# A change to a kernel

A Trainium2 kernel in raw Bass. Each change is traced through the code before it is run; then its result is given, and at the end why.

## The inputs

From the reference program:

~~~python
kernel_name = 'mk_gnn_preln_d1_gnn_r8_93fdd7'
_drawn_inputs = setup_inputs
def setup_inputs(seed: int=0):
    np.random.seed(seed)
    _w = jnp.asarray
    def _rec_inputs():
        import jax
        import jax.numpy as jnp
        _gk = jax.random.key(seed)
        x = -0.000202 + 1 * jax.random.normal(jax.random.fold_in(_gk, 1), (6250, 128), jnp.float32)
        _s = jax.random.randint(jax.random.fold_in(_gk, 2), (100000,), 0, 6250, jnp.int32)
        _d = jax.random.randint(jax.random.fold_in(_gk, 3), (100000,), 0, 6250, jnp.int32)
        _loop = jnp.arange(6250, dtype=jnp.int32)
        src = jnp.concatenate([_s, _d, _loop])
        dst = jnp.concatenate([_d, _s, _loop])
        _o = jnp.argsort(dst, stable=True)
        src = src[_o]
        dst = dst[_o]
        edge_type_3 = jax.random.randint(jax.random.fold_in(_gk, 12), (206250,), 0, 3, jnp.int32)
        node_type_3 = jax.random.randint(jax.random.fold_in(_gk, 13), (6250,), 0, 3, jnp.int32)
        return (x, src, dst, edge_type_3, node_type_3)
    x, src, dst, edge_type_3, node_type_3 = _rec_inputs()
    def _L0_gnn_setup():
        import jax, jax.numpy as jnp
        import numpy as np
        N_NODES = 6250
        N_EDGES = 100000
        D = 128
        T = 3
        NODE_IN = D + T * D
        key = jax.random.key(seed)
        ks = jax.random.split(key, 8)
        scale = 0.05
        return {'node_feature': jax.random.normal(ks[0], (N_NODES, D), jnp.float32), 'W_e': jax.random.normal(ks[1], (T, D, D), jnp.float32) * scale, 'b_e': jnp.zeros((T, D), jnp.float32), 'W_n': jax.random.normal(ks[2], (T, D, NODE_IN), jnp.float32) * scale, 'b_n': jnp.zeros((T, D), jnp.float32), 'edge_src': jax.random.randint(ks[3], (N_EDGES,), 0, N_NODES, jnp.int32), 'edge_dst': jax.random.randint(ks[4], (N_EDGES,), 0, N_NODES, jnp.int32), 'edge_type': jax.random.randint(ks[5], (N_EDGES,), 0, T, jnp.int32), 'node_type': jax.random.randint(ks[6], (N_NODES,), 0, T, jnp.int32)}
    _L0_gnn_all = _L0_gnn_setup()
    _L0_gnn_in = {k: v for k, v in _L0_gnn_all.items() if k in ('W_e', 'b_e', 'W_n', 'b_n')}
    del _L0_gnn_all
    return {'x': x, 'src': src, 'dst': dst, 'edge_type_3': edge_type_3, 'node_type_3': node_type_3, 'L0_gnn_W_e': _L0_gnn_in['W_e'], 'L0_gnn_b_e': _L0_gnn_in['b_e'], 'L0_gnn_W_n': _L0_gnn_in['W_n'], 'L0_gnn_b_n': _L0_gnn_in['b_n']}
def setup_inputs(seed=0):
    import zlib
    import numpy as np
    out = dict(_drawn_inputs(seed))
    spreads = {'L0_gnn_b_e': (0.0, 0.1), 'L0_gnn_b_n': (0.0, 0.1)}
    factors = {}
    for name, (base, spread) in spreads.items():
        noise = np.random.default_rng([zlib.crc32(name.encode()), seed]).standard_normal(out[name].shape)
        drawn = base * np.exp(spread * noise) if base else spread * noise
        out[name] = jnp.asarray(drawn.astype(out[name].dtype))
    for name, factor in factors.items():
        out[name] = (out[name] * factor).astype(out[name].dtype)
    return out
~~~

## The kernel

This version passes the check below. Parts that the changes do not touch are left out, as marked.

~~~python
import concourse.bass as bass
from concourse import mybir
from contextlib import ExitStack
F32 = mybir.dt.float32
I32 = mybir.dt.int32
BF16 = mybir.dt.bfloat16
F16 = mybir.dt.float16
ALU = mybir.AluOpType
ACT = mybir.ActivationFunctionType
AX_X = mybir.AxisListType.X
P = 128
T = 3
EPS = 1e-5
TPG = 4
GE = TPG * P
UN = 4
CHUNKS = (8, 24)
FAR = 1 << 20
PAD_TYPE = -8000000
BATCHES = 22
BG = 6
SLOTS = 6
OFF = (0, 3, 9, 11)
WID = (8, 8, 7, 9)
WS = 9
MID = 9
LEFT = 12
WG = 20
HB = 50
HH = HB // 2
HOTS = 3
MC = 7
SLOPE = 15.5
SLACK = 64
def build(nc, x, src, dst, etype, ntype, w_e, b_e, w_n, b_n, out):
    N, D = x.shape
    E = src.shape[0]
    NB = -(-N // P)
    NF = N // P
    NR = N - NF * P
    G = -(-E // GE)
    GF = E // GE
    ER = E - GF * GE
    GB = -(-G // P)
    TD = T * D
    ND = BATCHES * BG
    NS = G - ND
    GD = NS
    NQ = T * BATCHES
    NA = LEFT + NB * P + WG
    NP = D // P + T
    EW = GB * GE
    SB_ = -(-GD // P)
    DB = GD // P
    assert D == P and NR and ER and GF == G - 1 and GB == 4 and NB == MC * 7 and NB < HB
    assert 5 * EW <= T * NA and SLOTS >= GB and OFF[-1] + WS == WG and BG * WG <= 128 and T * HB * WS < 2048
    assert SLOPE * G * 1.0 <= N and DB >= 1
    table = nc.dram_tensor("message_table", [N, TD], F32, kind="Internal").ap()
    table_rows = table.rearrange("n (t d) -> (n t) d", t=T)
    D0, D1 = 1, NS - 4
    DENSE = [("build", k) for k in range(BG)]
    for q in range(1, NQ):
        for k in range(BG):
# ... lines 64 to 66 left out
    def pieces(s):
        if s < D0 or s > D1:
            return []
        n, m = len(DENSE), D1 - D0 + 1
        return DENSE[n * (s - D0) // m:n * (s - D0 + 1) // m]
    PROD_STEP = {i: s for s in range(NS) for kind, i in pieces(s) if kind == "prod"}
    LAST = [PROD_STEP[q * MC + MC - 1] for q in range(NQ)]
    def done_in(g):
        if g < GD:
            return g
        return LAST[NQ - BATCHES + (g - GD) // BG] + 3
    READY = [max(done_in(g) for g in range(G) if SLOPE * g - SLACK <= (i + 1) * P - 1) for i in range(NB)]
    ORDER = sorted(range(NB), key=lambda i: (READY[i], i))
    FIN = []
    for i in ORDER:
        FIN.append(max(READY[i] + 1, FIN[-1] + 2 if FIN else 0))
    STEPS = FIN[-1] + 2
    ADD_S, ADD_D, THROUGH = [], [], []
    n = 0
    for s in range(STEPS):
        if s < NS:
            n += 1
            ADD_S.append(n)
        for q in range(NQ):
            if LAST[q] + 3 == s:
                n += BG
                ADD_D.append(n)
        THROUGH.append(n)
    def sums_of(s):
        return [q for q in range(NQ) if LAST[q] + 1 == s]
    def turns_of(s):
        return [q for q in range(NQ) if LAST[q] + 2 == s]
    def adds_of(s):
        return [q for q in range(NQ) if LAST[q] + 3 == s]
    def fin_at(s):
        return [j for j in range(NB) if FIN[j] == s]
    def split_step(m):
        t, c = divmod(m, MC)
        return c // 2 if t == 0 else PROD_STEP[(t * BATCHES - 1) * MC + c] + 1
    SPLIT = [split_step(m) for m in range(T * MC)]
    def splits_at(s):
        return [m for m in range(T * MC) if SPLIT[m] == s]
    with ExitStack() as ctx:
        def sb(name, shape, dt=F32):
            return ctx.enter_context(nc.sbuf_tensor(name, shape, dt))
        def sem(name):
            return ctx.enter_context(nc.semaphore(name))
        acc = sb("acc", [P, T, NA])
# ... lines 115 to 119 left out
        def prep(a, k):
            return a[:, k * EW:(k + 1) * EW].rearrange("p (b j) -> p b j", b=GB)
# ... lines 122 to 129 left out
        AB = HB * BG * WG
        JW = HB * sum(WID)
        JAT = [HB * sum(WID[:u]) for u in range(TPG)]
# ... lines 133 to 136 left out
        xb = arena[:, 0:NB * D]
        wn_raw = arena[:, NB * D:NB * D + T * NP * D].rearrange("p (t i) -> p t i", t=T)
        lhot = sb("lhot", [P, HOTS, TPG, P], BF16)
        onehot = sb("onehot", [P, 4, TPG, T * WS])
        iota_w = sb("iota_w", [P, T * WS])
        iota_c = sb("iota_c", [P, 1])
        iota_j = {w: sb(f"iota_j{w}", [P, HB * w], F16) for w in sorted(set(WID))}
        iota_l = sb("iota_l", [P, P], F16)
        ident = sb("ident", [P, P])
# ... lines 146 to 148 left out
        all_ok = sb("all_ok", [P, 1])
        rest_row = sb("rest_row", [1, 1])
        idx = sb("idx", [P, NS, TPG], I32)
        key = sb("key", [P, GD, TPG])
        jkey = sb("jkey", [P, ND, TPG])
        lkey = sb("lkey", [P, ND, TPG])
        col_s = sb("col_s", [1, -(-GD // 4) * 4], I32)
# ... lines 156 to 158 left out
        bias = [spare[0:3, (1 + k) * TD:(2 + k) * TD] for k in range(2)]
# ... lines 160 to 165 left out
        wnT = sb("wnT", [P, NP, TD])
# ... lines 167 to 175 left out
        rstd = sb("rstd", [P, NB])
        nbias = sb("nbias", [P, NB])
        eps = sb("eps", [P, 1])
        zero = sb("zero", [P, 1])
        work = sb("work", [P, 4 * TD + 8 * D])
        msg = work[:, 0:4 * TD].rearrange("p (s t) -> p s t", s=4)
        h = work[:, 4 * TD:4 * TD + 4 * D].rearrange("p (s d) -> p s d", s=4)
        hT = work[:, 4 * TD + 4 * D:4 * TD + 8 * D].rearrange("p (s d) -> p s d", s=4)
        st = [work[:, a * MC * D:(a + 1) * MC * D].rearrange("p (h d) -> p h d", h=MC) for a in range(2)]
        h_own = work[:, 4 * TD + 4 * D:4 * TD + 6 * D].rearrange("p (s d) -> p s d", s=2)
        hT_own = work[:, 4 * TD + 6 * D:4 * TD + 8 * D].rearrange("p (s d) -> p s d", s=2)
        xr = sb("xr", [P, 4, D])
        slots = sb("slots", [BG * WG, 2, D])
        ps = [ctx.enter_context(nc.psum_tensor(f"ps{i}", [P, 512], F32)) for i in range(8)]
# ... lines 190 to 193 left out
        psS = ps[0]
        psB = ps[1:5]
        psQ = ps[5:7]
        psF = ps[7]
# ... lines 198 to 220 left out
        turn_t = sem("turn_t")
        turn_a = sem("turn_a")
        turn_d = sem("turn_d")
# ... lines 224 to 227 left out
        h_ok = sem("h_ok")
        h_t = sem("h_t")
        hT_ok = sem("hT_ok")
# ... lines 231 to 235 left out
        grp_mm = sem("grp_mm")
# ... lines 237 to 247 left out
        d_turn = sem("d_turn")
        x_ld = [sem(f"x_ld{i}") for i in range(4)]
        o_st = [sem(f"o_st{i}") for i in range(4)]
        own_h = sem("own_h")
        own_add = sem("own_add")
        own_t = sem("own_t")
        own_st = sem("own_st")
        fin_mm = sem("fin_mm")
        fin_part = sem("fin_part")
        fin_ok = sem("fin_ok")
# ... lines 258 to 268 left out
        fb_xh = sem("fb_xh")
        fb_t = sem("fb_t")
        fb_hT = sem("fb_hT")
# ... lines 272 to 281 left out
        ROWS_OUT = [16 * len(range(s, NB, UN)) for s in range(UN)]
        SETS = "AAADDDADAD"
        EDGE_LOADS = 3 * (GB + 1) + 1
        CUTS = (0,) + CHUNKS + (NB,)
        def blk(i):
            return slice(i * D, (i + 1) * D)
        def act_has(i):
            return i % 2 == 0 or i < CHUNKS[1] - 3
        def set_sem(m):
            e = SETS[m]
            return turn_a if e == "A" else turn_d, SETS[:m + 1].count(e)
        def span_of(b, a, z):
            return max(a, b * P), min(z, (b + 1) * P)
        block = ctx.enter_context(nc.Block())
        @block.sync
        def _(sp):
# ... lines 298 to 314 left out
            for i in range(NB):
                sp.wait_ge(tab_msg[i % UN], i // UN + 1)
                n = min(P, N - i * P)
                sp.dma_start(table[i * P:i * P + n, :], msg[0:n, i % UN, :]).then_inc(tab_out[i % UN], 16)
            for s in range(UN):
                sp.wait_ge(tab_out[s], ROWS_OUT[s])
            def load_planes(m):
                t, c = divmod(m, MC)
                if m == 0:
                    sp.wait_ge(ctl_ok, 1)
                if m >= 2:
                    sp.wait_ge(m_low, m - 1)
                full = min(MC, NF - c * MC)
                at = c * MC * P
                sp.dma_start(st[m % 2][:, 0:full, :], table[at:at + full * P, t * D:(t + 1) * D]
                             .rearrange("(h p) d -> p h d", p=P)).then_inc(m_in[m % 2], 16)
                if full < MC:
                    sp.dma_start(st[m % 2][0:NR, full, :], table[NF * P:N, t * D:(t + 1) * D]).then_inc(m_in[m % 2], 16)
            def load_x(j):
                i = ORDER[j]
                if j >= 4:
                    sp.wait_ge(o_st[j % 4], 16 * (j // 4))
                n = min(P, N - i * P)
                sp.dma_start(xr[0:n, j % 4, :], x[i * P:i * P + n, :]).then_inc(x_ld[j % 4], 16)
            def store(j):
                i = ORDER[j]
                sp.wait_ge(fin_ok, j + 1)
                n = min(P, N - i * P)
                sp.dma_start(out[i * P:i * P + n, :], xr[0:n, j % 4, :]).then_inc(o_st[j % 4], 16)
# ... lines 344 to 357 left out
        def _(pool):
# ... lines 359 to 372 left out
                          allow_small_or_imprecise_dtypes=True).then_inc(consts, 1)
            pool.iota(iota_l[:, :], [[1, P]], base=1, channel_multiplier=0,
                      allow_small_or_imprecise_dtypes=True).then_inc(consts, 1)
            pool.wait_ge(turn_a, 3)
            for s in range(UN):
                pool.wait_ge(tab_out[s], ROWS_OUT[s])
            for g in range(NS):
                if g >= SLOTS:
# ... lines 381 to 405 left out
        def _(pe):
            n = [0]
            def weight(a):
                if n[0] >= 2:
                    pe.wait_ge(w_c, n[0] - 1)
                pe.transpose(psT[n[0] % 2][:, 0:P], a, ident[:, :]).then_inc(w_t, 1)
                n[0] += 1
# ... lines 413 to 417 left out
            def tr(i):
                pe.wait_ge(h_ok, i + 1)
                pe.transpose(psT[i % 2][:, 0:P], h[:, i % UN, :], ident[:, :]).then_inc(h_t, 1)
            def mm(i):
                s = i % UN
                if i >= UN:
                    pe.wait_ge(tab_msg[s], i // UN)
                pe.matmul(psH[s][:, 0:TD], ones[:, :], be_3[:, :], start=True, stop=False)
                pe.wait_ge(hT_ok, i + 1)
                pe.matmul(psH[s][:, 0:TD], hT[:, s, :], weT[:, :], start=False, stop=True).then_inc(tab_mm, 1)
            def turn(m, cols):
                if m >= 2:
                    pe.wait_ge(*set_sem(m - 2))
                for u in range(TPG):
                    t = pe.transpose(psE[m % 2][:, u * P:(u + 1) * P], cols(u), ident[:, :])
                t.then_inc(turn_t, 1)
            def part(u):
                return slice(u * P, (u + 1) * P)
# ... lines 436 to 463 left out
            pe.wait_ge(ok_all, 1)
            pe.matmul(psF[0:1, 0:P], all_ok[:, 0:1], ident[:, :], start=True, stop=True).then_inc(ctl_t, 1)
            def gathered(s):
                pe.wait_ge(landed[s % SLOTS], 16 * TPG * (s // SLOTS + 1))
                pe.wait_ge(hot_ok, s + 1)
                if s >= 1:
                    pe.wait_ge(acc_add, ADD_S[s - 1])
                to = psS[:, 0:T * WG].rearrange("p (t w) -> p t w", t=T)
                for u in range(TPG):
                    m = pe.matmul(to[:, :, OFF[u]:OFF[u] + WS], rows[:, s % SLOTS, u, :],
                                  onehot[:, s % 4, u, :].rearrange("p (t w) -> p t w", t=T),
                                  start=(u == 0), stop=(u == TPG - 1), skip_group_check=True)
                m.then_inc(grp_mm, 1)
            def count(i):
                pe.wait_ge(dhot_ok, i + 1)
                for half in range(2):
                    m = 2 * i + half
                    if m >= 4:
                        pe.wait_ge(d_count, m - 3)
                    to = psB[m % 4][:, 0:HH * WG].rearrange("p (h w) -> p h w", w=WG)
                    for u in range(TPG):
                        a = JAT[u] + half * HH * WID[u]
                        t = pe.matmul(to[:, :, OFF[u]:OFF[u] + WID[u]], lhot[:, i % HOTS, u, 0:P],
                                      jhot[:, i % HOTS, a:a + HH * WID[u]],
                                      start=(u == 0), stop=(u == TPG - 1), skip_group_check=True)
                    t.then_inc(d_build, 1)
            def product(i):
                q, c = divmod(i, MC)
                if c == 0:
                    pe.wait_ge(d_count, 2 * BG * (q + 1))
                    if q >= 2:
                        pe.wait_ge(acc_add, ADD_D[q - 2])
                if q % BATCHES == 0:
                    pe.wait_ge(m_low, (q // BATCHES) * MC + c + 1)
                for e in range(MC):
                    m = pe.matmul(psQ[q % 2][0:BG * WG, 0:3 * D], counts[q % 2][:, c * MC + e, :],
                                  planes[:, c * MC + e, :, :].rearrange("p v d -> p (v d)"), start=(c + e == 0),
                                  stop=(c == MC - 1 and e == MC - 1))
                m.then_inc(d_prod, 1)
            def turn_slots(q):
                pe.wait_ge(d_sum, q + 1)
                pe.transpose(psQ[q % 2][:, 3 * D:3 * D + BG * WG], slots[:, q % 2, :],
                             ident[0:BG * WG, 0:BG * WG]).then_inc(d_turn, 1)
            def own_transpose(j):
                pe.wait_ge(own_h, j + 1)
                if j >= 1:
                    pe.wait_ge(fin_ok, j)
                pe.transpose(psF[:, TD:TD + P], h_own[:, j % 2, :], ident[:, :]).then_inc(own_t, 1)
            def finish(j):
                i = ORDER[j]
                pe.wait_ge(own_st, j + 1)
                pe.wait_ge(acc_add, THROUGH[READY[i]])
                pe.matmul(psF[:, 0:TD], ones[:, :], bn_3[:, :], start=True, stop=False)
                pe.matmul(psF[:, 0:TD], hT_own[:, j % 2, :], wnT[:, 0, :], start=False, stop=False)
                for t in range(T):
                    m = pe.matmul(psF[:, 0:TD], nodes[:, t, i * P:(i + 1) * P], wnT[:, 1 + t, :],
                                  start=False, stop=(t == T - 1))
                m.then_inc(fin_mm, 1)
            pe.wait_ge(w_c, n[0])
            pe.wait_ge(ctl_ok, 1)
            for s in range(STEPS):
                if s < NS:
                    gathered(s)
                for j in fin_at(s - 1):
                    finish(j)
                for j in fin_at(s):
                    own_transpose(j)
                for kind, i in pieces(s)[:1]:
                    if kind == "build":
                        count(i)
                    else:
                        product(i)
                for q in turns_of(s):
                    turn_slots(q)
                for kind, i in pieces(s)[1:]:
                    if kind == "build":
                        count(i)
                    else:
                        product(i)
            rest = pe.value_load(flag[0:1, 0:1], min_val=0, max_val=1)
            with pe.If(rest > 0):
                turns = pe.alloc_register("turns")
# ... lines 546 to 554 left out
                        m.then_inc(fb_mm, 1)
                with pe.Fori(0, NB) as i:
                    pe.wait_ge(fb_h, i + 1)
                    pe.transpose(psF[:, TD:TD + P], h_own[:, 0, :], ident[:, :]).then_inc(fb_t, 1)
                    pe.wait_ge(fb_hT, i + 1)
                    pe.matmul(psF[:, 0:TD], ones[:, :], bn_3[:, :], start=True, stop=False)
                    pe.matmul(psF[:, 0:TD], hT_own[:, 0, :], wnT[:, 0, :], start=False, stop=False)
                    for t in range(T):
                        m = pe.matmul(psF[:, 0:TD], fb_stage[:, t, :], wnT[:, 1 + t, :],
                                      start=False, stop=(t == T - 1))
                    m.then_inc(fb_fin, 1)
        @block.scalar
        def _(act):
# ... lines 568 to 575 left out
            def weight(o, a):
                act.wait_ge(w_t, n[0] + 1)
                act.copy(o, psT[n[0] % 2][:, 0:a]).then_inc(w_c, 1)
                n[0] += 1
            def deviations(c):
                a, b = CUTS[c], CUTS[c + 1]
                act.wait_ge(var_ok, c + 1)
                act.activation(std[:, a:b], mv[:, a:b, 1], ACT.Sqrt, bias=eps[:, 0:1]).then_inc(std_ok, 1)
            def norm(i):
                act.activation(h[:, i % UN, :], xb[:, blk(i)], ACT.Relu, scale=rstd[:, i:i + 1],
                               bias=nbias[:, i:i + 1]).then_inc(h_ok, 1)
            def copy_t(i):
                act.wait_ge(h_t, i + 1)
                if i >= 4:
                    act.wait_ge(tab_mm, i - 3)
                act.copy(hT[:, i % UN, :], psT[i % 2][:, 0:P]).then_inc(hT_ok, 1)
            def relu(i):
                act.wait_ge(tab_mm, i + 1)
                if i >= UN:
                    act.wait_ge(tab_out[i % UN], 16 * (i // UN))
                act.activation(msg[:, i % UN, :], psH[i % UN][:, 0:TD], ACT.Relu).then_inc(tab_msg[i % UN], 1)
            act.wait_ge(zeroed, 2)
# ... lines 598 to 633 left out
            def counted(i):
                q, k = divmod(i, BG)
                if k == 0 and q >= 2:
                    act.wait_ge(d_prod, (q - 1) * MC)
                for half in range(2):
                    m = 2 * i + half
                    act.wait_ge(d_build, m + 1)
                    act.copy(counts[q % 2][:, half * HH:(half + 1) * HH, k * WG:(k + 1) * WG],
                             psB[m % 4][:, 0:HH * WG].rearrange("p (h w) -> p h w", w=WG)).then_inc(d_count, 1)
            def split(m):
                t, c = divmod(m, MC)
                to = slice(c * MC, (c + 1) * MC)
                act.wait_ge(m_in[m % 2], 16 * sum(2 if a % MC == MC - 1 else 1 for a in range(m % 2, m + 1, 2)))
                if t >= 1:
                    act.wait_ge(d_prod, (t * BATCHES - 1) * MC + c + 1)
                act.copy(planes[:, to, 0, :], st[m % 2][:, :, :]).then_inc(m_top, 1)
                act.wait_ge(m_rest, m + 1)
                act.copy(planes[:, to, 1, :], st[m % 2][:, :, :]).then_inc(m_mid, 1)
            def own_norm(j):
                i = ORDER[j]
                act.wait_ge(x_ld[j % 4], 16 * (j // 4 + 1))
                if j >= 2:
                    act.wait_ge(own_t, j - 1)
                    act.wait_ge(own_add, j - 1)
                act.activation(h_own[:, j % 2, :], xr[:, j % 4, :], ACT.Relu, scale=rstd[:, i:i + 1],
                               bias=nbias[:, i:i + 1]).then_inc(own_h, 1)
            def own_copy(j):
                act.wait_ge(own_t, j + 1)
                if j >= 2:
                    act.wait_ge(fin_mm, j - 1)
                act.copy(hT_own[:, j % 2, :], psF[:, TD:TD + P]).then_inc(own_st, 1)
            for s in range(STEPS):
                for j in fin_at(s):
                    own_copy(j)
                for kind, i in pieces(s):
                    if kind == "build":
                        counted(i)
                for m in splits_at(s):
                    split(m)
                for j in fin_at(s + 1):
                    own_norm(j)
            rest = act.value_load(flag[0:1, 0:1], min_val=0, max_val=1)
            with act.If(rest > 0):
                act.wait_ge(d_prod, NQ * MC)
                for a in range(4):
                    act.wait_ge(o_st[a], 16 * len(range(a, NB, 4)))
# ... lines 680 to 693 left out
                def again(i, n, at):
                    act.wait_ge(fb_row, i + 1)
                    act.dma_start(xr[0:n, 0, :], x[at, :]).then_inc(fb_x, 16)
                    act.wait_ge(fb_x, i * 16 + 16)
                    act.activation(h_own[:, 0, :], xr[:, 0, :], ACT.Relu, scale=rstd[:, bass.ds(i, 1)],
                                   bias=nbias[:, bass.ds(i, 1)]).then_inc(fb_h, 1)
                    act.copy(fb_stage[:, :, :], nodes[:, :, bass.ds(i * P, P)])
                    act.wait_ge(fb_t, i + 1)
                    act.copy(hT_own[:, 0, :], psF[:, TD:TD + P]).then_inc(fb_hT, 1)
                    act.wait_ge(fb_row, i + 2)
                    act.dma_start(out[at, :], xr[0:n, 0, :]).then_inc(fb_out, 16)
                    act.wait_ge(fb_out, i * 16 + 16)
                with act.Fori(0, NF) as i:
# ... lines 707 to 709 left out
        def _(dve):
            c = [0]
            def link(ins):
                c[0] += 1
                ins.then_inc(dv, 1)
                dve.wait_ge(dv, c[0])
# ... lines 716 to 727 left out
            def three_rows(b, to):
                part, top = bias_p, bias_h
                link(dve.tensor_copy(top[:, 0, :], bias[b]))
                link(dve.tensor_tensor(part[:, 0, :], bias[b], top[:, 0, :], ALU.subtract))
                link(dve.tensor_copy(top[:, 1, :], part[:, 0, :]))
                link(dve.tensor_tensor(part[:, 1, :], part[:, 0, :], top[:, 1, :], ALU.subtract))
                link(dve.tensor_copy(top[:, 2, :], part[:, 1, :]))
                link(dve.tensor_scalar(to, top[:, 0, :], pick[:, 0:1], None, ALU.mult))
                link(dve.scalar_tensor_tensor(out=to, in0=top[:, 1, :], scalar=pick[:, 1:2], in1=to,
                                              op0=ALU.mult, op1=ALU.add))
                return dve.scalar_tensor_tensor(out=to, in0=top[:, 2, :], scalar=pick[:, 2:3], in1=to,
                                                op0=ALU.mult, op1=ALU.add)
            dve.wait_ge(bias_in, 32)
            three_rows(0, be_3[:, :]).then_inc(bias_ok, 1)
            def sums(i):
                dve.bn_stats(stats[:, i % 4, :], xb[:, blk(i)]).then_inc(stat, 1)
            def moments(i):
                dve.wait_ge(stat, i + 1)
                return dve.bn_aggr(mv[:, i, :], stats[:, i % 4, :])
            def chunk_stats(a, b):
                sums(a)
                for i in range(a, b):
                    if i + 1 < b:
                        sums(i + 1)
                    m = moments(i)
                m.then_inc(var_ok, 1)
            def inverses(k):
                a, b = CUTS[k], CUTS[k + 1]
                dve.wait_ge(std_ok, k + 1)
                link(dve.reciprocal(rstd[:, a:b], std[:, a:b]))
                dve.scalar_tensor_tensor(out=nbias[:, a:b], in0=mv[:, a:b, 0], scalar=-1.0, in1=rstd[:, a:b],
                                         op0=ALU.mult, op1=ALU.mult).then_inc(norm_ok, 1)
            def relu(i):
                dve.wait_ge(tab_mm, i + 1)
                if i >= UN:
                    dve.wait_ge(tab_out[i % UN], 16 * (i // UN))
                dve.tensor_scalar(msg[:, i % UN, :], psH[i % UN][:, 0:TD], 0.0, None, ALU.max).then_inc(tab_msg[i % UN], 1)
# ... lines 765 to 779 left out
            def parts(a, u):
                return a[:, :, u * P:(u + 1) * P]
# ... lines 782 to 816 left out
            def take(to, b, m, a, z):
                dve.wait_ge(turn_t, m + 1)
                at = psE[m % 2][:, :].rearrange("p (u g) -> p u g", u=TPG)[:, :, a - b * P:z - b * P]
                return to.rearrange("p g u -> p u g"), at
# ... lines 821 to 857 left out
            def hot(s):
                if s >= 4:
                    dve.wait_ge(grp_mm, s - 3)
                dve.tensor_tensor(onehot[:, s % 4, :, :], iota_b, key[:, s, :].unsqueeze(2).to_broadcast(shape),
                                  ALU.is_equal).then_inc(hot_ok, 1)
            cols = [dve.alloc_register(f"col{k}") for k in range(4)]
            dense_cols = [dve.alloc_register(f"dense_col{k}") for k in range(8)]
            def at_col(reg):
                return bass.ds(dve.snap(reg, min_val=0, max_val=NA - WG), WG)
            def add_to(there, sums_, count):
                if count > 1:
                    dve.wait_ge(acc_add, count - 1)
                dve.tensor_tensor(there, sums_, there, ALU.add).then_inc(acc_add, 1)
            def add(s):
                if s % 4 == 0:
                    dve.load(cols, col_s[0:1, s:s + 4])
                dve.wait_ge(grp_mm, s + 1)
                add_to(acc[:, :, at_col(cols[s % 4])], psS[:, 0:T * WG].rearrange("p (t w) -> p t w", t=T), ADD_S[s])
            def dense_hot(i):
                q, k = divmod(i, BG)
                t, b = divmod(q, BATCHES)
                g = b * BG + k
                if i >= HOTS:
                    dve.wait_ge(d_build, 2 * (i - HOTS + 1))
                for u in range(TPG):
                    w = WID[u]
                    dve.tensor_scalar(jhot[:, i % HOTS, JAT[u]:JAT[u] + HB * w], iota_j[w][:, :],
                                      float(t * HB * w), jkey[:, g, u:u + 1], ALU.add, ALU.is_equal)
                dve.tensor_tensor(lhot[:, i % HOTS, :, :], iota_l[:, :].unsqueeze(1).to_broadcast([P, TPG, P]),
                                  lkey[:, g, :].unsqueeze(2).to_broadcast([P, TPG, P]), ALU.is_equal).then_inc(dhot_ok, 1)
            def dense_add(q):
                t, b = divmod(q, BATCHES)
                dve.load(dense_cols, col_d[0:1, b, :])
                dve.wait_ge(d_turn, q + 1)
                for k in range(BG):
                    add_to(acc[:, t, at_col(dense_cols[k])], psQ[q % 2][:, 3 * D + k * WG:3 * D + (k + 1) * WG],
                           ADD_D[q] - BG + k + 1)
            def dense_sum(q):
                dve.wait_ge(d_prod, (q + 1) * MC)
                if q >= 2:
                    dve.wait_ge(d_turn, q - 1)
                dve.tensor_reduce(slots[:, q % 2, :], psQ[q % 2][0:BG * WG, 0:3 * D].rearrange("p (v d) -> p d v", v=3),
                                  AX_X, ALU.add).then_inc(d_sum, 1)
            def plane_rests(m):
                tt, c = divmod(m, MC)
                to = slice(c * MC, (c + 1) * MC)
                dve.wait_ge(m_top, m + 1)
                dve.tensor_tensor(st[m % 2][:, :, :], st[m % 2][:, :, :], planes[:, to, 0, :], ALU.subtract).then_inc(m_rest, 1)
                dve.wait_ge(m_mid, m + 1)
                dve.tensor_tensor(planes[:, to, 2, :], st[m % 2][:, :, :], planes[:, to, 1, :], ALU.subtract).then_inc(m_low, 1)
            def own(j):
                dve.wait_ge(own_h, j + 1)
                dve.tensor_tensor(xr[:, j % 4, :], xr[:, j % 4, :], h_own[:, j % 2, :], ALU.add).then_inc(own_add, 1)
            def finish(j):
                i = ORDER[j]
                dve.wait_ge(own_add, j + 1)
                dve.wait_ge(fin_mm, j + 1)
                for t in range(T):
                    if t:
                        dve.wait_ge(fin_part, (T - 1) * j + t)
                    dve.scalar_tensor_tensor(out=xr[:, j % 4, :], in0=psF[:, t * D:(t + 1) * D], scalar=mask[:, t, i:i + 1],
                                             in1=xr[:, j % 4, :], op0=ALU.mult, op1=ALU.add).then_inc(
                                                 fin_part if t < T - 1 else fin_ok, 1)
            dve.wait_ge(tab_mm, NB)
            hot(0)
            dve.wait_ge(acc_zero, 3)
            for s in range(STEPS):
                if s + 1 < NS:
                    hot(s + 1)
                if s < NS:
                    add(s)
                for j in fin_at(s):
                    own(j)
                for j in fin_at(s - 1):
                    finish(j)
                for kind, i in pieces(s + 1):
                    if kind == "build":
                        dense_hot(i)
                for m in splits_at(s):
                    plane_rests(m)
                for q in sums_of(s):
                    dense_sum(q)
                for q in adds_of(s):
                    dense_add(q)
            rest = dve.value_load(flag[0:1, 0:1], min_val=0, max_val=1)
            with dve.If(rest > 0):
                dve.wait_ge(fb_iota, 1)
# ... lines 945 to 947 left out
                def rest_group(r):
                    dve.scalar_tensor_tensor(out=fb_idx, in0=fb_raw[:, 0, :], scalar=float(T), in1=fb_raw[:, 1, :],
                                             op0=ALU.mult, op1=ALU.add)
                    dve.scalar_tensor_tensor(out=fb_key[0], in0=fb_raw[:, 2, :], scalar=float(T), in1=fb_raw[:, 1, :],
                                             op0=ALU.mult, op1=ALU.add)
                    dve.drain()
                    dve.tensor_scalar(fb_idx, fb_idx, 0, None, ALU.max)
                    dve.tensor_scalar(fb_key[0], fb_key[0], 1.0, None, ALU.add)
                    dve.drain()
                    dve.sem_inc(fb_go, 1)
                    with dve.Fori(0, NB) as k:
                        dve.tensor_tensor(fb_one, fb_iw.unsqueeze(1).to_broadcast(wide),
                                          fb_key[0].unsqueeze(2).to_broadcast(wide), ALU.is_equal).then_inc(fb_hot, 1)
                        dve.wait_ge(fb_hot, r * NB + (k + 1))
                        dve.tensor_scalar(fb_key[1], fb_key[0], float(TD), None, ALU.subtract)
                        dve.wait_ge(fb_mm, r * NB + (k + 1))
                        there = nodes[:, :, bass.ds(k * P, P)]
                        dve.tensor_tensor(there, psS[:, 0:TD].rearrange("p (n t) -> p t n", t=T), there,
                                          ALU.add).then_inc(fb_add, 1)
                        dve.wait_ge(fb_add, r * NB + (k + 1))
                        dve.tensor_copy(fb_key[0], fb_key[1])
                        dve.drain()
                    dve.sem_inc(fb_free, 1)
# ... lines 971 to 979 left out
                rest_group(GF)
                with dve.Fori(0, NB) as i:
                    dve.wait_ge(fb_h, i + 1)
                    dve.tensor_tensor(xr[:, 0, :], xr[:, 0, :], h_own[:, 0, :], ALU.add).then_inc(fb_xh, 1)
                    dve.wait_ge(fb_xh, i + 1)
                    dve.wait_ge(fb_fin, i + 1)
                    for t in range(T):
# ... lines 987 to 991 left out
_INS = ["x", "src", "dst", "edge_type_3", "node_type_3", "L0_gnn_W_e", "L0_gnn_b_e", "L0_gnn_W_n", "L0_gnn_b_n"]
def kernel(**inputs):
# ... lines 994 to 999 left out
    for name in _INS:
        a = _np.ascontiguousarray(inputs[name])
        arrays[f"in_{name}_dram"] = a
        args.append(nc.dram_tensor(f"in_{name}_dram", a.shape, _mybir.dt.from_np(a.dtype), kind="ExternalInput").ap())
    shape = _np.shape(inputs["x"])
    out = nc.dram_tensor("out_dram", shape, _mybir.dt.float32, kind="ExternalOutput").ap()
# ... lines 1006 to 1009 left out
~~~

## The check

Each version is built for the chip and then run in the instruction-level simulator with its race detector on. The run must end, and the outputs must be finite and agree with the reference within bounds. A version can fail by a data race, a semaphore race, a deadlock, NaN or inf, wrong values, a read of memory that it has not written, or a refusal by the build. The simulator fills memory that was never written with NaN and refuses most reads of bytes that still belong to an earlier tile.

## Change 1, to the kernel above

~~~diff
--- before.py
+++ after.py
@@ -19,7 +19,8 @@
 PAD_TYPE = -8000000
 BATCHES = 22
 BG = 6
-SLOTS = 6
+SLOTS = 7
+GS = 2
 OFF = (0, 3, 9, 11)
 WID = (8, 8, 7, 9)
 WS = 9
@@ -28,7 +29,7 @@
 WG = 20
 HB = 50
 HH = HB // 2
-HOTS = 3
+HOTS = 4
 MC = 7
 SLOPE = 15.5
 SLACK = 64
@@ -56,8 +57,11 @@
     assert 5 * EW <= T * NA and SLOTS >= GB and OFF[-1] + WS == WG and BG * WG <= 128 and T * HB * WS < 2048
     assert SLOPE * G * 1.0 <= N and DB >= 1
     table = nc.dram_tensor("message_table", [N, TD], F32, kind="Internal").ap()
+    own_x = nc.dram_tensor("own_x", [NB * P, D], F32, kind="Internal").ap()
+    own_hT = nc.dram_tensor("own_hT", [NB, D, P], F32, kind="Internal").ap()
     table_rows = table.rearrange("n (t d) -> (n t) d", t=T)
-    D0, D1 = 1, NS - 4
+    NSS = -(-NS // GS)
+    D0, D1 = 0, NSS - 2
     DENSE = [("build", k) for k in range(BG)]
     for q in range(1, NQ):
         for k in range(BG):
@@ -69,40 +73,42 @@
             return []
         n, m = len(DENSE), D1 - D0 + 1
         return DENSE[n * (s - D0) // m:n * (s - D0 + 1) // m]
-    PROD_STEP = {i: s for s in range(NS) for kind, i in pieces(s) if kind == "prod"}
+    PROD_STEP = {i: s for s in range(NSS) for kind, i in pieces(s) if kind == "prod"}
     LAST = [PROD_STEP[q * MC + MC - 1] for q in range(NQ)]
     def done_in(g):
         if g < GD:
-            return g
-        return LAST[NQ - BATCHES + (g - GD) // BG] + 3
+            return g // GS
+        return LAST[NQ - BATCHES + (g - GD) // BG] + 2
     READY = [max(done_in(g) for g in range(G) if SLOPE * g - SLACK <= (i + 1) * P - 1) for i in range(NB)]
     ORDER = sorted(range(NB), key=lambda i: (READY[i], i))
     FIN = []
     for i in ORDER:
-        FIN.append(max(READY[i] + 1, FIN[-1] + 2 if FIN else 0))
+        FIN.append(max(READY[i] + 1, FIN[-1] + 1 if FIN else 0))
     STEPS = FIN[-1] + 2
     ADD_S, ADD_D, THROUGH = [], [], []
     n = 0
     for s in range(STEPS):
-        if s < NS:
+        for q in range(NQ):
+            if LAST[q] + 2 == s:
+                n += BG
+                ADD_D.append(n)
+        for g in range(s * GS, min(s * GS + GS, NS)):
             n += 1
             ADD_S.append(n)
-        for q in range(NQ):
-            if LAST[q] + 3 == s:
-                n += BG
-                ADD_D.append(n)
         THROUGH.append(n)
     def sums_of(s):
         return [q for q in range(NQ) if LAST[q] + 1 == s]
     def turns_of(s):
+        return [q for q in range(NQ) if LAST[q] + 1 == s]
+    def adds_of(s):
         return [q for q in range(NQ) if LAST[q] + 2 == s]
-    def adds_of(s):
-        return [q for q in range(NQ) if LAST[q] + 3 == s]
+    def groups(s):
+        return range(s * GS, min(s * GS + GS, NS))
     def fin_at(s):
         return [j for j in range(NB) if FIN[j] == s]
     def split_step(m):
         t, c = divmod(m, MC)
-        return c // 2 if t == 0 else PROD_STEP[(t * BATCHES - 1) * MC + c] + 1
+        return c // 4 if t == 0 else PROD_STEP[(t * BATCHES - 1) * MC + c] + 1
     SPLIT = [split_step(m) for m in range(T * MC)]
     def splits_at(s):
         return [m for m in range(T * MC) if SPLIT[m] == s]
@@ -138,7 +144,7 @@
         wn_raw = arena[:, NB * D:NB * D + T * NP * D].rearrange("p (t i) -> p t i", t=T)
         lhot = sb("lhot", [P, HOTS, TPG, P], BF16)
         onehot = sb("onehot", [P, 4, TPG, T * WS])
-        iota_w = sb("iota_w", [P, T * WS])
+        iota_w = sb("iota_w", [P, T * WS], F16)
         iota_c = sb("iota_c", [P, 1])
         iota_j = {w: sb(f"iota_j{w}", [P, HB * w], F16) for w in sorted(set(WID))}
         iota_l = sb("iota_l", [P, P], F16)
@@ -149,7 +155,7 @@
         all_ok = sb("all_ok", [P, 1])
         rest_row = sb("rest_row", [1, 1])
         idx = sb("idx", [P, NS, TPG], I32)
-        key = sb("key", [P, GD, TPG])
+        key = sb("key", [P, GD, TPG], F16)
         jkey = sb("jkey", [P, ND, TPG])
         lkey = sb("lkey", [P, ND, TPG])
         col_s = sb("col_s", [1, -(-GD // 4) * 4], I32)
@@ -182,8 +188,9 @@
         h = work[:, 4 * TD:4 * TD + 4 * D].rearrange("p (s d) -> p s d", s=4)
         hT = work[:, 4 * TD + 4 * D:4 * TD + 8 * D].rearrange("p (s d) -> p s d", s=4)
         st = [work[:, a * MC * D:(a + 1) * MC * D].rearrange("p (h d) -> p h d", h=MC) for a in range(2)]
-        h_own = work[:, 4 * TD + 4 * D:4 * TD + 6 * D].rearrange("p (s d) -> p s d", s=2)
-        hT_own = work[:, 4 * TD + 6 * D:4 * TD + 8 * D].rearrange("p (s d) -> p s d", s=2)
+        hT_own = work[:, 4 * TD + 4 * D:4 * TD + 8 * D].rearrange("p (s d) -> p s d", s=4)
+        fb_h_own = work[:, 0:D]
+        fb_hT_own = work[:, D:2 * D]
         xr = sb("xr", [P, 4, D])
         slots = sb("slots", [BG * WG, 2, D])
         ps = [ctx.enter_context(nc.psum_tensor(f"ps{i}", [P, 512], F32)) for i in range(8)]
@@ -248,10 +255,10 @@
         d_turn = sem("d_turn")
         x_ld = [sem(f"x_ld{i}") for i in range(4)]
         o_st = [sem(f"o_st{i}") for i in range(4)]
-        own_h = sem("own_h")
-        own_add = sem("own_add")
-        own_t = sem("own_t")
-        own_st = sem("own_st")
+        xh_ok = sem("xh_ok")
+        xh_out = sem("xh_out")
+        hT_out = [sem(f"hT_out{i}") for i in range(UN)]
+        hT_ld = [sem(f"hT_ld{i}") for i in range(4)]
         fin_mm = sem("fin_mm")
         fin_part = sem("fin_part")
         fin_ok = sem("fin_ok")
@@ -283,6 +290,7 @@
         SETS = "AAADDDADAD"
         EDGE_LOADS = 3 * (GB + 1) + 1
         CUTS = (0,) + CHUNKS + (NB,)
+        KEPT = (0, 13, 26, 38, NB)
         def blk(i):
             return slice(i * D, (i + 1) * D)
         def act_has(i):
@@ -316,6 +324,16 @@
                 sp.wait_ge(tab_msg[i % UN], i // UN + 1)
                 n = min(P, N - i * P)
                 sp.dma_start(table[i * P:i * P + n, :], msg[0:n, i % UN, :]).then_inc(tab_out[i % UN], 16)
+                sp.wait_ge(hT_ok, i + 1)
+                sp.dma_start(own_hT[i, :, :], hT[:, i % UN, :]).then_inc(hT_out[i % UN], 16)
+                if i + 1 in KEPT:
+                    a = KEPT[KEPT.index(i + 1) - 1]
+                    sp.wait_ge(xh_ok, i + 1)
+                    sp.dma_start(own_x[a * P:(i + 1) * P, :].rearrange("(b p) d -> p b d", p=P),
+                                 xb[:, a * D:(i + 1) * D].rearrange("p (b d) -> p b d", d=D)).then_inc(xh_out, 16)
+            for s in range(UN):
+                sp.wait_ge(hT_out[s], 16 * len(range(s, NB, UN)))
+            sp.wait_ge(xh_out, 16 * (len(KEPT) - 1))
             for s in range(UN):
                 sp.wait_ge(tab_out[s], ROWS_OUT[s])
             def load_planes(m):
@@ -335,7 +353,8 @@
                 if j >= 4:
                     sp.wait_ge(o_st[j % 4], 16 * (j // 4))
                 n = min(P, N - i * P)
-                sp.dma_start(xr[0:n, j % 4, :], x[i * P:i * P + n, :]).then_inc(x_ld[j % 4], 16)
+                sp.dma_start(xr[0:n, j % 4, :], own_x[i * P:i * P + n, :]).then_inc(x_ld[j % 4], 16)
+                sp.dma_start(hT_own[:, j % 4, :], own_hT[i, :, :]).then_inc(hT_ld[j % 4], 16)
             def store(j):
                 i = ORDER[j]
                 sp.wait_ge(fin_ok, j + 1)
@@ -373,6 +392,9 @@
                           allow_small_or_imprecise_dtypes=True).then_inc(consts, 1)
             pool.iota(iota_l[:, :], [[1, P]], base=1, channel_multiplier=0,
                       allow_small_or_imprecise_dtypes=True).then_inc(consts, 1)
+            for i in range(NB):
+                pool.wait_ge(h_ok, i + 1)
+                pool.tensor_tensor(xb[:, blk(i)], xb[:, blk(i)], h[:, i % UN, :], ALU.add).then_inc(xh_ok, 1)
             pool.wait_ge(turn_a, 3)
             for s in range(UN):
                 pool.wait_ge(tab_out[s], ROWS_OUT[s])
@@ -466,9 +488,9 @@
             def gathered(s):
                 pe.wait_ge(landed[s % SLOTS], 16 * TPG * (s // SLOTS + 1))
                 pe.wait_ge(hot_ok, s + 1)
-                if s >= 1:
+                if s % GS == 0 and s:
                     pe.wait_ge(acc_add, ADD_S[s - 1])
-                to = psS[:, 0:T * WG].rearrange("p (t w) -> p t w", t=T)
+                to = psS[:, s % GS * T * WG:(s % GS + 1) * T * WG].rearrange("p (t w) -> p t w", t=T)
                 for u in range(TPG):
                     m = pe.matmul(to[:, :, OFF[u]:OFF[u] + WS], rows[:, s % SLOTS, u, :],
                                   onehot[:, s % 4, u, :].rearrange("p (t w) -> p t w", t=T),
@@ -504,42 +526,37 @@
                 pe.wait_ge(d_sum, q + 1)
                 pe.transpose(psQ[q % 2][:, 3 * D:3 * D + BG * WG], slots[:, q % 2, :],
                              ident[0:BG * WG, 0:BG * WG]).then_inc(d_turn, 1)
-            def own_transpose(j):
-                pe.wait_ge(own_h, j + 1)
+            def finish(j):
+                i = ORDER[j]
+                pe.wait_ge(hT_ld[j % 4], 16 * (j // 4 + 1))
                 if j >= 1:
                     pe.wait_ge(fin_ok, j)
-                pe.transpose(psF[:, TD:TD + P], h_own[:, j % 2, :], ident[:, :]).then_inc(own_t, 1)
-            def finish(j):
-                i = ORDER[j]
-                pe.wait_ge(own_st, j + 1)
                 pe.wait_ge(acc_add, THROUGH[READY[i]])
                 pe.matmul(psF[:, 0:TD], ones[:, :], bn_3[:, :], start=True, stop=False)
-                pe.matmul(psF[:, 0:TD], hT_own[:, j % 2, :], wnT[:, 0, :], start=False, stop=False)
+                pe.matmul(psF[:, 0:TD], hT_own[:, j % 4, :], wnT[:, 0, :], start=False, stop=False)
                 for t in range(T):
                     m = pe.matmul(psF[:, 0:TD], nodes[:, t, i * P:(i + 1) * P], wnT[:, 1 + t, :],
                                   start=False, stop=(t == T - 1))
                 m.then_inc(fin_mm, 1)
             pe.wait_ge(w_c, n[0])
             pe.wait_ge(ctl_ok, 1)
+            def piece(kind, i):
+                if kind == "build":
+                    count(i)
+                else:
+                    product(i)
             for s in range(STEPS):
-                if s < NS:
-                    gathered(s)
-                for j in fin_at(s - 1):
+                for g in groups(s):
+                    gathered(g)
+                todo = pieces(s)
+                for kind, i in todo[:2]:
+                    piece(kind, i)
+                for j in fin_at(s):
                     finish(j)
-                for j in fin_at(s):
-                    own_transpose(j)
-                for kind, i in pieces(s)[:1]:
-                    if kind == "build":
-                        count(i)
-                    else:
-                        product(i)
+                for kind, i in todo[2:]:
+                    piece(kind, i)
                 for q in turns_of(s):
                     turn_slots(q)
-                for kind, i in pieces(s)[1:]:
-                    if kind == "build":
-                        count(i)
-                    else:
-                        product(i)
             rest = pe.value_load(flag[0:1, 0:1], min_val=0, max_val=1)
             with pe.If(rest > 0):
                 turns = pe.alloc_register("turns")
@@ -555,10 +572,10 @@
                         m.then_inc(fb_mm, 1)
                 with pe.Fori(0, NB) as i:
                     pe.wait_ge(fb_h, i + 1)
-                    pe.transpose(psF[:, TD:TD + P], h_own[:, 0, :], ident[:, :]).then_inc(fb_t, 1)
+                    pe.transpose(psF[:, TD:TD + P], fb_h_own, ident[:, :]).then_inc(fb_t, 1)
                     pe.wait_ge(fb_hT, i + 1)
                     pe.matmul(psF[:, 0:TD], ones[:, :], bn_3[:, :], start=True, stop=False)
-                    pe.matmul(psF[:, 0:TD], hT_own[:, 0, :], wnT[:, 0, :], start=False, stop=False)
+                    pe.matmul(psF[:, 0:TD], fb_hT_own, wnT[:, 0, :], start=False, stop=False)
                     for t in range(T):
                         m = pe.matmul(psF[:, 0:TD], fb_stage[:, t, :], wnT[:, 1 + t, :],
                                       start=False, stop=(t == T - 1))
@@ -582,12 +599,15 @@
                 act.wait_ge(var_ok, c + 1)
                 act.activation(std[:, a:b], mv[:, a:b, 1], ACT.Sqrt, bias=eps[:, 0:1]).then_inc(std_ok, 1)
             def norm(i):
+                if i >= UN:
+                    act.wait_ge(xh_ok, i - UN + 1)
                 act.activation(h[:, i % UN, :], xb[:, blk(i)], ACT.Relu, scale=rstd[:, i:i + 1],
                                bias=nbias[:, i:i + 1]).then_inc(h_ok, 1)
             def copy_t(i):
                 act.wait_ge(h_t, i + 1)
                 if i >= 4:
                     act.wait_ge(tab_mm, i - 3)
+                    act.wait_ge(hT_out[i % UN], 16 * (i // UN))
                 act.copy(hT[:, i % UN, :], psT[i % 2][:, 0:P]).then_inc(hT_ok, 1)
             def relu(i):
                 act.wait_ge(tab_mm, i + 1)
@@ -649,29 +669,13 @@
                 act.copy(planes[:, to, 0, :], st[m % 2][:, :, :]).then_inc(m_top, 1)
                 act.wait_ge(m_rest, m + 1)
                 act.copy(planes[:, to, 1, :], st[m % 2][:, :, :]).then_inc(m_mid, 1)
-            def own_norm(j):
-                i = ORDER[j]
-                act.wait_ge(x_ld[j % 4], 16 * (j // 4 + 1))
-                if j >= 2:
-                    act.wait_ge(own_t, j - 1)
-                    act.wait_ge(own_add, j - 1)
-                act.activation(h_own[:, j % 2, :], xr[:, j % 4, :], ACT.Relu, scale=rstd[:, i:i + 1],
-                               bias=nbias[:, i:i + 1]).then_inc(own_h, 1)
-            def own_copy(j):
-                act.wait_ge(own_t, j + 1)
-                if j >= 2:
-                    act.wait_ge(fin_mm, j - 1)
-                act.copy(hT_own[:, j % 2, :], psF[:, TD:TD + P]).then_inc(own_st, 1)
+            act.wait_ge(xh_out, 16 * (len(KEPT) - 1))
             for s in range(STEPS):
-                for j in fin_at(s):
-                    own_copy(j)
                 for kind, i in pieces(s):
                     if kind == "build":
                         counted(i)
                 for m in splits_at(s):
                     split(m)
-                for j in fin_at(s + 1):
-                    own_norm(j)
             rest = act.value_load(flag[0:1, 0:1], min_val=0, max_val=1)
             with act.If(rest > 0):
                 act.wait_ge(d_prod, NQ * MC)
@@ -695,11 +699,11 @@
                     act.wait_ge(fb_row, i + 1)
                     act.dma_start(xr[0:n, 0, :], x[at, :]).then_inc(fb_x, 16)
                     act.wait_ge(fb_x, i * 16 + 16)
-                    act.activation(h_own[:, 0, :], xr[:, 0, :], ACT.Relu, scale=rstd[:, bass.ds(i, 1)],
+                    act.activation(fb_h_own, xr[:, 0, :], ACT.Relu, scale=rstd[:, bass.ds(i, 1)],
                                    bias=nbias[:, bass.ds(i, 1)]).then_inc(fb_h, 1)
                     act.copy(fb_stage[:, :, :], nodes[:, :, bass.ds(i * P, P)])
                     act.wait_ge(fb_t, i + 1)
-                    act.copy(hT_own[:, 0, :], psF[:, TD:TD + P]).then_inc(fb_hT, 1)
+                    act.copy(fb_hT_own, psF[:, TD:TD + P]).then_inc(fb_hT, 1)
                     act.wait_ge(fb_row, i + 2)
                     act.dma_start(out[at, :], xr[0:n, 0, :]).then_inc(fb_out, 16)
                     act.wait_ge(fb_out, i * 16 + 16)
@@ -871,8 +875,8 @@
             def add(s):
                 if s % 4 == 0:
                     dve.load(cols, col_s[0:1, s:s + 4])
-                dve.wait_ge(grp_mm, s + 1)
-                add_to(acc[:, :, at_col(cols[s % 4])], psS[:, 0:T * WG].rearrange("p (t w) -> p t w", t=T), ADD_S[s])
+                dve.wait_ge(grp_mm, min(s - s % GS + GS, NS))
+                add_to(acc[:, :, at_col(cols[s % 4])], psS[:, s % GS * T * WG:(s % GS + 1) * T * WG].rearrange("p (t w) -> p t w", t=T), ADD_S[s])
             def dense_hot(i):
                 q, k = divmod(i, BG)
                 t, b = divmod(q, BATCHES)
@@ -905,12 +909,9 @@
                 dve.tensor_tensor(st[m % 2][:, :, :], st[m % 2][:, :, :], planes[:, to, 0, :], ALU.subtract).then_inc(m_rest, 1)
                 dve.wait_ge(m_mid, m + 1)
                 dve.tensor_tensor(planes[:, to, 2, :], st[m % 2][:, :, :], planes[:, to, 1, :], ALU.subtract).then_inc(m_low, 1)
-            def own(j):
-                dve.wait_ge(own_h, j + 1)
-                dve.tensor_tensor(xr[:, j % 4, :], xr[:, j % 4, :], h_own[:, j % 2, :], ALU.add).then_inc(own_add, 1)
             def finish(j):
                 i = ORDER[j]
-                dve.wait_ge(own_add, j + 1)
+                dve.wait_ge(x_ld[j % 4], 16 * (j // 4 + 1))
                 dve.wait_ge(fin_mm, j + 1)
                 for t in range(T):
                     if t:
@@ -918,27 +919,30 @@
                     dve.scalar_tensor_tensor(out=xr[:, j % 4, :], in0=psF[:, t * D:(t + 1) * D], scalar=mask[:, t, i:i + 1],
                                              in1=xr[:, j % 4, :], op0=ALU.mult, op1=ALU.add).then_inc(
                                                  fin_part if t < T - 1 else fin_ok, 1)
+            def hots(s):
+                for kind, i in pieces(s):
+                    if kind == "build":
+                        dense_hot(i)
             dve.wait_ge(tab_mm, NB)
-            hot(0)
+            dve.wait_ge(xh_out, 16 * (len(KEPT) - 1))
+            for g in groups(0):
+                hot(g)
+            hots(0)
             dve.wait_ge(acc_zero, 3)
             for s in range(STEPS):
-                if s + 1 < NS:
-                    hot(s + 1)
-                if s < NS:
-                    add(s)
-                for j in fin_at(s):
-                    own(j)
                 for j in fin_at(s - 1):
                     finish(j)
-                for kind, i in pieces(s + 1):
-                    if kind == "build":
-                        dense_hot(i)
+                for q in adds_of(s):
+                    dense_add(q)
+                for g in groups(s + 1):
+                    hot(g)
+                hots(s + 1)
+                for q in sums_of(s):
+                    dense_sum(q)
+                for g in groups(s):
+                    add(g)
                 for m in splits_at(s):
                     plane_rests(m)
-                for q in sums_of(s):
-                    dense_sum(q)
-                for q in adds_of(s):
-                    dense_add(q)
             rest = dve.value_load(flag[0:1, 0:1], min_val=0, max_val=1)
             with dve.If(rest > 0):
                 dve.wait_ge(fb_iota, 1)
@@ -980,7 +984,7 @@
                 rest_group(GF)
                 with dve.Fori(0, NB) as i:
                     dve.wait_ge(fb_h, i + 1)
-                    dve.tensor_tensor(xr[:, 0, :], xr[:, 0, :], h_own[:, 0, :], ALU.add).then_inc(fb_xh, 1)
+                    dve.tensor_tensor(xr[:, 0, :], xr[:, 0, :], fb_h_own, ALU.add).then_inc(fb_xh, 1)
                     dve.wait_ge(fb_xh, i + 1)
                     dve.wait_ge(fb_fin, i + 1)
                     for t in range(T):
~~~

### Trace

1. Hunks in order.
 - Constants: `SLOTS` 6→7, `GS = 2`, `HOTS` 3→4.
 - DRAM `own_x`, `own_hT`; `NSS`; `D0, D1 = 0, NSS - 2`.
 - Schedule: a step holds two sparse groups, dense adds come before sparse adds, a finish may come every step.
 - `iota_w` and `key` become F16.
 - `h_own` goes; `hT_own` has four slots over old `hT`; `fb_h_own`, `fb_hT_own` sit in `work`.
 - Semaphores `own_*` go; `xh_ok`, `xh_out`, `hT_out`, `hT_ld` come.
 - SP stores hT and x+h to DRAM and reloads both in `load_x`.
 - Pool adds h into `xb`.
 - PE: two groups in `psS`, new `finish`, new piece order.
 - ACT: extra waits, own_norm and own_copy go.
 - DVE: reordered step loop, `own` goes.
 - Fallback: renamed buffers.

2. Numbers. N=6250, NB=49, NR=106, E=206250, G=403, ND=132, NS=GD=271, NSS=136, NQ=66. Dense pieces are 396 builds and 462 products, 858 in all, over 135 steps: 6.356 a step, so 6 or 7, and any two adjacent steps hold at most 13. The interleaving lines are partly left out; the printed loop head suggests build, product alternating with a seventh product ending each q.

3. Is the in-place `xb` add ordered? Pool waits `h_ok >= i+1`, so norm(i), the reader of block i, is finished, and norm itself came after the statistics through `norm_ok`. Slot h[i%4] is rewritten only after `act.wait_ge(xh_ok, i - UN + 1)`: i=4 waits 1, i=48 waits 45. Pool's operands share partitions and are fp32 in SBUF, so they are legal. Block 48's rows 106–127 were already read by the old norm, so no new bytes are consumed unwritten by ACT's standard; `own_x` has 49*128 rows. Closed.

4. Do the `xb` stores hit a reused arena? The last store, blocks 38–48, ends at `xh_out` 64. ACT waits 16*4=64 before its step loop (counts), and DVE waits it before `hots(0)` (jhot). Pool does not wait `xh_out` before gathering into `rows`. The layout of `rows` is left out; the assertion `SLOTS >= GB` suggests rows also holds early edge loads while xb is live, which would make it separate. Nothing printed shows an overlap.

5. Is hT safe? SP stores after `hT_ok >= i+1`; `copy_t(4)` waits `hT_out[0] >= 16`, `copy_t(48)` waits 192 = 12 stores. Each slot has one store in flight. Could this lock? Store i-4 needs `tab_msg` of row i-4, made by relu(i-4), and mm(i) already required that relu. ACT's order is left out; any skew under four rows works. SP's wait on `xh_ok` 13 needs norm(12) and Pool only.

6. Does `hT_own` collide? `st` covers elements 0–1791 of `work`; `hT_own` is 2048–2559, exactly old hT. SP passes all `hT_out` and `tab_out` waits before any load, so the table matmuls are done. Reload j waits `o_st[j%4] >= 16*(j//4)`, which implies `fin_ok`, hence fin_mm of j-4. `st` overlaps h up to 1791; Pool's last read of h is behind SP's `xh_ok` 49. DRAM reads follow full `xh_out` and `hT_out` counts on the same engine, as the Trainium skill's DMA page demands. Closed.

7. `psS` with two groups. Group 0 uses columns 0–59, group 1 columns 60–119. By the Trainium skill's PSUM page, group 1's start clears the bank's bits, not data; group 0 has stopped by then, so its sums stay. Overlap inside a group (0–8, 3–11, ...) accumulates or overwrites per column as intended. Does DVE read while PE writes the bank? add(0) waits grp_mm 2, both groups; gathered(2) waits `ADD_S[1]`, both adds; the last, g=270, waits min(272,271)=271. Closed.

8. `onehot` has four slots: in step s DVE writes 2s+2, 2s+3, with waits grp_mm 2s-1 and 2s; PE finished through group 2s-1 in the step before, which is grp_mm 2s. `hot_ok` for 2s was given earlier. No cycle.

9. Can `hots(s+1)`, now ahead of `add(s)`, lock? PE step s+1 begins by waiting for add(s), so every `d_build` that `dense_hot` waits for must lie in step ≤ s. dense_hot(i) needs count(i-4). Seven alternating pieces hold at most four builds, so i-4 is in an earlier step. The exception is step 0: pieces 0–5 are six builds; dense_hot(4) waits d_build 2, dense_hot(5) waits 4. PE in step 0 has no acc_add wait, and counts 0 and 1 need dhot 1, 2 only, with ACT copying out. Step 1's build 8 waits d_build 10, count(4), in step 0. Closed by HOTS=4.

10. Products. Product(q,0) waits `ADD_D[q-2]`, added in DVE step LAST[q-2]+2, at the step's head. It lies 15 entries (14 in the tail) after the last product of q-2, hence at least two steps later. At equality DVE's dense_add needs `d_turn` from PE step s-1. Closed.

11. Planes. Product(22,c) comes 13 entries after product(21,c); adjacent steps hold at most 13, so it is at least two steps on, while the split is one step on and `plane_rests` ends that step. For t=0, splits 0–3 are in step 0 and 4–6 in step 1; products 0–2 run in step 1, 3–6 in step 2. Both meet their m_low.

12. psQ: dense_sum at LAST+1, turn at the end of PE's same step waits `d_sum`. `slots[q%2]` is guarded by d_turn q-1. The count order: ADD_D is numbered before the step's sparse adds, and DVE runs dense_add before add, so `acc_add` matches.

13. Finish. PE in step FIN waits `fin_ok >= j`; DVE finishes j-1 at the head of step FIN[j-1]+1 ≤ s, before anything depending on PE step s. `THROUGH[READY]` closes in step s-1 at latest. FIN rises strictly. x_ld and hT_ld counts are 16*(j//4+1). The removed own_add wait is replaced by x_ld, since xr already holds x+h. STEPS=FIN+2 covers the last DVE finish. SP's step loop is left out.

14. F16 `key`: sparse groups are 0–270, while padding lies in group 402, dense, with fp32 jkey. One-hot values up to 27 are exact in F16. The lines writing key are left out; scratch use with large integers would lose bits, which nothing printed shows.

15. Space: rows grows 2048 B, lhot 1024 B, jhot by one slot, key shrinks 2168 B; the arena total cannot be formed. Semaphores grow by six net; the total is left out.

16. Weighing: no printed line yields a fault. The riskiest new access is the SP store of `xb` beside arena reuse, closed for ACT and DVE by their `xh_out` waits of 64. Residual risks are the unseen key writer, the placement of `rows`, space and SP's loop. The forecast is a pass.

Verdict before the run: it passes the check (chance of passing: 77 in 100).

### Result

The version failed with a data race.

~~~text
PsumBankConflict: PSUM bank conflict (core 0): PE WRITE(ps4) and the earlier Activation READ(ps4) both use PSUM bank 4, partitions 0-31, and nothing orders them: the earlier instruction is Activation instruction #164 and engine PE is only synchronized with Activation instructions through #163.
Prior Instruction I-15163 : ACT TensorCopy wait:S[turn_t]>=9 out=[dt.float32@jkey_set+452:[[528, 128], [1, 4], [4, 19]]] in=[dt.float32@ps4_set:[[512, 128], [128, 4], [1, 19]]]  update:S[turn_a]++1
Current Instruction I-4665 :  PE Matmult out=[dt.float32@ps4_set:[[512, 128], [20, 25], [1, 8]]] in=[dt.bfloat16@arena_set+13800:[[18400, 128], [1, 200]], dt.bfloat16@lhot_set+512:[[2048, 128], [1, 128]]] start_tensor_calc=True stop_tensor_calc=False tile_size=(128, 128) tile_position=(0, 0) 
~~~

## Trying a fix

PE writes ps4 while nothing orders it behind Activation #164's read of ps4. `lhot_set+512` is slot 1 and ps4 is `psB[3]`, so the writer is the second half of `count(1)`. The reader waits `turn_t` 9, hence set m=8, `psE[0]`, filling jkey groups 113 to 131. `turn` waits only for set m-2, so nothing in it waits for set 8's `turn_a` 5, and `count` skips its wait for m below 4. `D0 = 0` set this off: `count(1)` now runs in step 0, ahead of any `acc_add` wait. Before, `gathered(1)` waited first for add(0), behind `acc_zero`, which likely carried the order. PE needs `set_sem(8)` once before its loop. Set 9, on DVE, is likely covered by `hot_ok`.

~~~diff
--- before.py
+++ after.py
@@ -541,4 +541,5 @@
             pe.wait_ge(w_c, n[0])
             pe.wait_ge(ctl_ok, 1)
+            pe.wait_ge(*set_sem(8))
             def piece(kind, i):
                 if kind == "build":
~~~

`set_sem(8)` is `turn_a` at 5, the increment on Activation #164 itself, so every `count` follows that read. All ten turns are likely issued before this point, so the copy can finish and the wait cannot lock. No space or semaphore is added. The fault appeared in step 0, so most of the new schedule is still unrun: the left-out SP and Pool loops, arena reuse and F16 keys may hide a second fault. Chance of passing: 72 in 100.

The patched version passed the check.

The run passed. It bears out that set 8's copy was the unordered reader: `set_sem(8)` waits for that copy's own increment. It cures the fault and undoes nothing of the change. Standing before the loop, it also holds `gathered(0)`, `gathered(1)` and `count(0)`, which is more order than the reported pair needs. That `hot_ok` covers set 9 guesses at left-out lines, as does the part given to `acc_zero`. The patched version was not run on a chip.

## Why change 1 failed

The rule is the message's and the Trainium skill's PSUM page's: ACT reading and PE writing one bank and quadrant need a semaphore between them, whatever bytes each touches. Program order on each engine gives none.

Before the change builds began in step 1. PE came there behind `pe.wait_ge(acc_add, ADD_S[s - 1])`, and DVE gave its first `dhot_ok` after `dve.wait_ge(acc_zero, 3)`. Both paths ran through `acc_zero`, which likely followed set 8 on ACT. The change takes both away, since `if s % GS == 0 and s` is false in step 0 and `hots(0)` stands above the `acc_zero` wait.

On a chip an overlap would raise `PSUM_COLLISION` and damage the keys; whether timing brings one is not run.

The trace in hindsight. Step 9 stopped short. It wrote "PE in step 0 has no acc_add wait" and used that only to rule out a deadlock, without asking what the wait had protected. No step followed the first writes of `psB`, m=0 to 3, which carry no `d_count` wait.

The printed code showed the danger: `psS`, `psB`, `psQ` and `psF` take all eight banks, so `psE` must share some of them; the waits in `turn` reach set 7 and no further; and between `pe.wait_ge(ctl_ok, 1)` and the loop no `turn_a` wait stands. The patched version puts one there. That `psE[0]` is ps4, the last bank of `psB`, and that no left-out line already orders PE behind set 8, is known from the message alone.

Step 16 was therefore false in its forecast of a pass, and it named the wrong riskiest access: the `xb` store, not the bank reuse.

To carry over. When a schedule change moves the first pieces of work ahead of a wait, list what that wait ordered by chance, above all the last readers of aliased PSUM banks whose own rotation waits stop two uses short of the end.
